# A change to a kernel

A Trainium2 kernel in raw Bass. Each change is traced through the code before it is run; then its result is given, and at the end why.

## The inputs

The reference program's inputs, by name, type and shape:

~~~text
x: float32 [4, 128, 64, 64]
L0_conv_dw_w: float32 [128, 1, 3, 3]
L0_conv_dw_b: float32 [128]
L0_conv_scale: float32 [1]
L0_conv_ln1_g: float32 [64]
L0_conv_ln1_b: float32 [64]
L0_conv_in_proj_w: float32 [256, 64]
L0_conv_conv_w: float32 [128, 1, 3, 3]
L0_conv_conv_b: float32 [128]
L0_conv_x_proj_w: float32 [4, 36, 128]
L0_conv_dt_w: float32 [4, 128, 4]
L0_conv_dt_b: float32 [4, 128]
L0_conv_A_logs: float32 [512, 16]
L0_conv_Ds: float32 [512]
L0_conv_out_norm_g: float32 [128]
L0_conv_out_norm_b: float32 [128]
L0_conv_out_proj_w: float32 [64, 128]
L0_conv_in_gamma: float32 [128]
L0_conv_in_beta: float32 [128]
L1_conv_ln0_g: float32 [128]
L1_conv_ln0_b: float32 [128]
L1_conv_ln1_g: float32 [128]
L1_conv_ln1_b: float32 [128]
L1_conv_ln2_g: float32 [128]
L1_conv_ln2_b: float32 [128]
L1_conv_W_out: float32 [128, 128]
L1_conv_W_whiten: float32 [128, 128]
L1_conv_W_key: float32 [512, 128]
L1_conv_W_recep: float32 [128, 128]
L1_conv_W_value: float32 [128, 512]
L2_conv_w_off: float32 [18, 64, 3, 3]
L2_conv_b_off: float32 [18]
L2_conv_w_def: float32 [64, 64, 3, 3]
L2_conv_b_def: float32 [64]
L2_conv_w_qkv: float32 [128, 64, 1, 1]
L2_conv_b_qkv: float32 [128]
L3_conv_kernel_td: float32 [128, 1, 9, 128]
L3_conv_kernel_dt: float32 [128, 1, 9, 128]
L3_conv_kernel_lr: float32 [128, 1, 9, 128]
L3_conv_kernel_rl: float32 [128, 1, 9, 128]
~~~

## The kernel

This version passes the check below. Parts that the changes do not touch are left out, as marked.

~~~python
from contextlib import ExitStack
import numpy as np
import concourse.bass as bass
from concourse import mybir
F32 = mybir.dt.float32
BF16 = mybir.dt.bfloat16
I32 = mybir.dt.int32
U32 = mybir.dt.uint32
ALU = mybir.AluOpType
ACT = mybir.ActivationFunctionType
AX_X = mybir.AxisListType.X
C = 128
# ... lines 13 to 15 left out
BANK = 512
NCH = L // BANK
ROWS = BANK // W
QUARTERS = 4
HP = H + 2
class Stage:
    FIRST = 110
    def __init__(self, nc, name, sems, first=FIRST):
        self.nc, self.first, self.count, self.held = nc, first, len(sems), ExitStack()
        self.sems = {s: self.held.enter_context(nc.semaphore(f"{name}_{s}", num=first + n))
                     for n, s in enumerate(sems)}
    def __getitem__(self, name):
        return self.sems[name]
    def end(self):
        self.nc.all_engine_barrier(sems_to_clear=range(self.first, self.first + self.count))
        self.held.close()
class LayerNorm:
    def __init__(self, st, banks, first, src, square, rstd, out, centre, avg, gain, bias, eps, name="", depth=2):
        self.st, self.banks, self.first, self.name, self.depth = st, banks, first, name, depth
        self.src, self.sq, self.rstd, self.out = src, square, rstd, out
        self.centre, self.avg, self.gain, self.bias, self.eps = centre, avg, gain, bias, eps
    def sem(self, what):
# ... lines 38 to 47 left out
        pe.matmul(self.cen(i), self.centre, self.part(self.src, i), start=True, stop=True)\
# ... lines 49 to 58 left out
    def act_log(self, act, i):
        act.wait_ge(self.sem("var"), i + 1)
        act.activation(self.part(self.rstd, i), self.var(i), ACT.Ln, bias=self.eps).then_inc(self.sem("logged"), 1)
    def act_exp(self, act, i):
        act.wait_ge(self.sem("logged"), i + 1)
        act.activation(self.part(self.rstd, i), self.part(self.rstd, i), ACT.Exp, scale=-0.5)\
# ... lines 65 to 68 left out
    def dve_scale(self, dve, i):
        dve.wait_ge(self.sem("rstd_done"), i + 1)
        dve.scalar_tensor_tensor(self.part(self.out, i), self.cen(i), self.gain, self.part(self.rstd, i),
                                 ALU.mult, ALU.mult).then_inc(self.sem("scaled"), 1)
# ... lines 73 to 81 left out
TABLES = "natural_log_exp_and_others"
# ... lines 83 to 85 left out
def load_quarters(sp, st, x, src, b):
    for q in range(QUARTERS):
        sp.dma_start(x[:, quarter(q)], src[bass.ts(b, C), quarter(q)]).then_inc(st[f"x_loaded_{q}"], 16)
def group_norm(st, x, xnorm_out, stats, mv, ps, gavg, eps):
    def vector(dve):
        for i in range(NCH):
            if i % (NCH // QUARTERS) == 0:
                dve.wait_ge(st[f"x_loaded_{i // (NCH // QUARTERS)}"], 16)
            last = dve.bn_stats(stats[:, i * 6:(i + 1) * 6], x[:, i * BANK:(i + 1) * BANK])
# ... lines 95 to 103 left out
        dve.scalar_tensor_tensor(mv[:, 4:5], mv[:, 3:4], mv[:, 3:4], mv[:, 1:2], ALU.mult, ALU.add)\
           .then_inc(st["gn_dve"], 1)
        dve.wait_ge(st["gn_act"], 2)
        dve.tensor_scalar(xnorm_out, x[:, :] if len(xnorm_out.shape) == 2 else
                          x[:, :].rearrange("p (h w) -> p h w", w=W),
                          mv[:, 2:3], mv[:, 6:7], ALU.subtract, ALU.mult).then_inc(st["gn_done"], 1)
# ... lines 110 to 114 left out
    def scalar(act):
        act.wait_ge(st["gn_pe"], 2)
        act.activation(mv[:, 5:6], ps[:, 0:1], ACT.Ln, bias=eps).then_inc(st["gn_act"], 1)
        act.wait_ge(st["gn_act"], 1)
        act.activation(mv[:, 6:7], mv[:, 5:6], ACT.Exp, scale=-0.5).then_inc(st["gn_act"], 1)
    return vector, tensor, scalar
GN_SEMS = LOAD_SEMS + ["gn_dve", "gn_pe", "gn_act", "gn_done"]
def layer0(nc, A, x_in, x_out):
    D = C // 2
    N = 16
    T = 1024
# ... lines 126 to 134 stand in the diff
        ident = sb("ident", [C, C])
        gavg = sb("gavg", [C, C])
        centre64 = sb("centre64", [C, C])
        avg64 = sb("avg64", [C, C])
        centre128 = sb("centre128", [C, C])
        avg128 = sb("avg128", [C, C])
        select = sb("select", [6 * N, 2 * N, C], BF16)
# ... lines 142 to 149 left out
        dt_comb = sb("dt_comb", [C, DIRS, C])
        dt_b = sb("dt_b", [C, DIRS])
        ds = sb("ds", [C, DIRS])
        ds_sum = sb("ds_sum", [C, 2])
        a_neg = sb("a_neg", [C, DIRS * N])
        eps = sb("eps", [C, 1])
        pad_y = sb("pad_y", [C, HP * HP])
        xd = sb("xd", [C, L])
        gate = sb("gate", [C, L])
        pad_t = sb("pad_t", [C, HP * HP])
        u = sb("u", [C, L])
# ... lines 161 to 171 stand in the diff
        mv = sb("mv", [C, 8])
        banks = ctx.enter_context(nc.psum_tensor("p0_banks", [C, 8, BANK], F32))
        delta, du = work[:, 0:2, :], work[:, 2:4, :]
        cv_taps, in_x, a_log = u[:, 0:6 * C], u[:, 6 * C:7 * C], u[:, 7 * C:7 * C + DIRS * N]
        xdt = u[0:4, 8 * C:12 * C].rearrange("p (k c) -> p k c", c=C)
# ... lines 177 to 182 stand in the diff
        g_pad = pad_y[:, :].rearrange("p (h w) -> p h w", w=HP)
        ln_pad = pad_t[:, :].rearrange("p (h w) -> p h w", w=HP)
        y_row = pad_y[:, 0:L]
        y_col = pad_t[:, 0:L]
        pieces = []
        for k in (0, 2, 1, 3):
            order = range(PIECES) if k < 2 else range(PIECES - 1, -1, -1)
            pieces += [(k, c * T) for c in order]
        G = len(pieces)
        def piece(i):
            return slice(i * BANK, (i + 1) * BANK)
# ... lines 194 to 196 left out
        st = Stage(nc, "l0w", ["loaded", "prep", "comb"])
        loads = [(ident, A["ident"]), (gavg, A["gavg"]), (centre64, A["centre64"]), (avg64, A["avg64"]),
                 (centre128, A["centre128"]), (avg128, A["avg128"]), (ut[0:6 * N, :], A["select"]),
                 (taps, A["l0_taps"]), (vecs, A["l0_vecs"]), (in_x, A["l0_in_x"]), (in_z, A["l0_in_z"]), (out_w, A["l0_out_w"]),
                 (bc_w, A["l0_bc_w"]), (xdt, A["l0_xdt"]), (dtw, A["l0_dtw"]), (dt_b, A["l0_dt_b"]),
                 (ds, A["l0_ds"]), (a_log, A["l0_a_log"]), (cv_taps, A["l0_cv_taps"])]
        with nc.Block() as block:
            @block.sync
            def _(sp):
                for dst, src in loads:
                    full = tuple(slice(None) for _ in dst.shape)
                    sp.dma_start(dst[full], src[full]).then_inc(st["loaded"], 16)
                sp.wait_ge(st["loaded"], 16 * len(loads))
            @block.scalar
            def _(act):
                act.wait_ge(st["loaded"], 16 * len(loads))
                act.activation(a_neg[:, :], a_log[:, :], ACT.Exp).then_inc(st["prep"], 1)
            @block.tensor
            def _(pe):
                pe.wait_ge(st["loaded"], 16 * len(loads))
                for k in range(DIRS):
# ... lines 218 to 221 left out
            def _(dve):
                dve.memset(eps[:, :], 1e-5)
                dve.wait_ge(st["loaded"], 16 * len(loads))
                for t in range(PE_TAPS):
                    dve.tensor_scalar(diag[:, t, :], ident[:, :], taps[:, t:t + 1], None, ALU.mult)
                for m in range(6):
                    dve.tensor_tensor(cv_w[:, m, :], in_x[:, :], cv_taps[:, m * C:(m + 1) * C], ALU.mult)
# ... lines 229 to 235 left out
        def image_stage(b):
# ... lines 237 to 241 left out
            with nc.Block() as block:
# ... lines 243 to 273 left out
                def _(act):
                    act.preload_act_table_set(TABLES)
# ... lines 276 to 282 left out
                def _(dve):
# ... lines 284 to 286 left out
                    for i in range(NCH + 2):
                        if i < NCH:
                            acc = u[:, piece(i)].rearrange("p (h w) -> p h w", w=W)
                            for t in range(PE_TAPS, 9):
                                if t == PE_TAPS:
                                    dve.tensor_scalar(acc, window(g_pad, i, t), taps[:, t:t + 1], vec(DW_B),
                                                      ALU.mult, ALU.add).then_inc(st["tap"], 1)
                                else:
                                    dve.wait_ge(st["tap"], i * (9 - PE_TAPS) + t - PE_TAPS)
                                    dve.scalar_tensor_tensor(acc, window(g_pad, i, t), taps[:, t:t + 1], acc,
                                                             ALU.mult, ALU.add).then_inc(st["tap"], 1)
# ... lines 298 to 304 left out
                    dve.scalar_tensor_tensor(xd[:, :], xd[:, :], vec(SCALE), xd[:, :], ALU.mult, ALU.add)\
                       .then_inc(st["gn_done"], 1)
            st.end()
        def bc_rows_of(g, part):
            k, at = pieces[g]
            c = at // T
# ... lines 311 to 323 stand in the diff
            def group_ps(q):
                return banks[:, 0:2, :] if q % 2 == 0 else banks[:, 6:8, :]
            def group_flat(q):
                return group_ps(q).rearrange("p a t -> p (a t)")
            with nc.Block() as block:
# ... lines 329 to 340 stand in the diff
                    pool.tensor_copy(out_cur[:, :], out_w[:, bass.ds(br, 1), :].rearrange("p a c -> p (a c)"))
                @block.vector
                def _(dve):
                    def rest(q):
# ... lines 345 to 351 stand in the diff
                        if q >= 2:
                            dve.wait_ge(stored[q % 2][2], 16 * (q // 2))
                        dve.tensor_tensor(split[:, q % 2, :], hs[:, q % 2, :], hi_mid[:, q % 2, 1, :],
                                          ALU.subtract).then_inc(st["lo"], 1)
                    def turn(q):
# ... lines 357 to 372 left out
                    turn(0)
                    turn(1)
                    rest(0)
                    turn(2)
                    low(0)
                    turn(3)
                    rest(1)
                    rest(2)
                    low(1)
                    rest(3)
                    low(2)
                    low(3)
                @block.tensor
                def _(pe):
                    def group(q):
                        src = (u if q < 2 else ut)
# ... lines 389 to 395 stand in the diff
                                last = pe.matmul(group_ps(q)[c * D:(c + 1) * D, j, :], bc_w[:, q // 2, :],
                                                 src[:, at:at + BANK], start=True, stop=True)
                        last.then_inc(st["bc"], 1)
                    for i in range(NCH):
# ... lines 400 to 421 left out
                def _(act):
# ... lines 423 to 425 left out
                    def silu(i):
                        act.wait_ge(st["conv"], i + 1)
                        act.activation(u[:, piece(i)], banks[:, 4 + i % 2, :], ACT.Silu, bias=vec(CONV_B))\
                           .then_inc(st["u_done"], 1)
                    def high_copy(q):
                        act.activation(ln_pad[D:C, 1 + q * QR:1 + (q + 1) * QR, 0:W],
# ... lines 432 to 441 stand in the diff
                            act.wait_ge(stored[q % 2][1], 16 * (q // 2))
                        act.activation(hi_mid[:, q % 2, 1, :], hs[:, q % 2, :], ACT.Copy).then_inc(st["mid"], 1)
                    act.wait_ge(st["border"], 1)
                    for q in range(Q):
                        high_copy(q)
                        gate_z(2 * q)
                        gate_z(2 * q + 1)
# ... lines 449 to 475 stand in the diff
                return x.rearrange("p a t -> p (a t)")
            def src(g, lo=0, n=T):
                k, at = pieces[g]
# ... lines 479 to 615 stand in the diff
                        y = (y_row if k % 2 == 0 else y_col)[:, at:at + T]
                        dve.wait_ge(st["y_done"], N * (g + 1))
                        if k < 2:
                            dve.scalar_tensor_tensor(y, src(g), ds_sum[:, k:k + 1], flat(y_ps), ALU.mult, ALU.add)\
                               .then_inc(st["y_kept"], 1)
                        else:
                            dve.tensor_tensor(y, y, flat(y_ps), ALU.add).then_inc(st["y_kept"], 1)
                    soft_sum(0)
# ... lines 624 to 672 stand in the diff
            norm = LayerNorm(st, banks, 0, y_row, square, rstd, u, centre128[:, :], avg128[:, :], vec(ON_G), None,
                             eps[:, :], depth=3)
            with nc.Block() as block:
                @block.sync
# ... lines 677 to 680 left out
                def _(dve):
# ... lines 682 to 686 left out
                    for i in range(NCH + 2):
                        if i < NCH:
                            norm.dve_scale(dve, i)
                            dve.wait_ge(st["scaled"], i + 1)
                            dve.scalar_tensor_tensor(u[:, piece(i)], u[:, piece(i)], vec(ON_B),
                                                     gate[:, piece(i)], ALU.add, ALU.mult).then_inc(st["gated"], 1)
# ... lines 693 to 697 left out
                def _(act):
                    act.preload_act_table_set(TABLES)
# ... lines 700 to 719 left out
        def finish_stage(b):
            st = Stage(nc, "l0e", LOAD_SEMS + ["dve", "logged", "std", "scaled", "leaky", "sum", "stored"])
            with nc.Block() as block:
                @block.sync
                def _(sp):
                    load_quarters(sp, st, u, x_in, b)
                    for q in range(QUARTERS):
                        sp.wait_ge(st["sum"], q + 1)
                        sp.dma_start(x_out[bass.ts(b, C), quarter(q)], u[:, quarter(q)]).then_inc(st["stored"], 16)
                    sp.wait_ge(st["stored"], 16 * QUARTERS)
                @block.scalar
                def _(act):
                    act.preload_act_table_set(TABLES)
                    act.wait_ge(st["dve"], 2)
                    act.activation(mv[:, 5:6], mv[:, 1:2], ACT.Ln, bias=eps[:, :]).then_inc(st["logged"], 1)
                    act.wait_ge(st["logged"], 1)
                    act.activation(mv[:, 6:7], mv[:, 5:6], ACT.Exp, scale=-0.5).then_inc(st["std"], 1)
                    act.wait_ge(st["dve"], 4)
                    for q in range(QUARTERS):
                        act.activation(xd[:, quarter(q)], xd[:, quarter(q)], ACT.Identity, scale=mv[:, 7:8],
                                       bias=mv[:, 4:5]).then_inc(st["scaled"], 1)
                @block.vector
                def _(dve):
# ... lines 743 to 754 left out
                    for q in range(QUARTERS):
                        dve.wait_ge(st["scaled"], q + 1)
                        dve.scalar_tensor_tensor(xd[:, quarter(q)], xd[:, quarter(q)], 0.01, xd[:, quarter(q)],
                                                 ALU.mult, ALU.max).then_inc(st["leaky"], 1)
                        dve.wait_ge(st["leaky"], q + 1)
                        dve.wait_ge(st[f"x_loaded_{q}"], 16)
                        dve.tensor_tensor(u[:, quarter(q)], u[:, quarter(q)], xd[:, quarter(q)], ALU.add)\
                           .then_inc(st["sum"], 1)
# ... lines 763 to 770 left out
def layer1(nc, A, x_in, x_out):
    HB = 4
    with ExitStack() as ctx:
        def sb(name, shape, dt=F32):
            return ctx.enter_context(nc.sbuf_tensor("s1_" + name, shape, dt))
# ... lines 776 to 797 left out
        banks = ctx.enter_context(nc.psum_tensor("p1_banks", [C, 8, BANK], F32))
# ... lines 799 to 802 left out
        st = Stage(nc, "l1w", ["loaded", "comb"])
# ... lines 804 to 806 left out
        with nc.Block() as block:
            @block.sync
            def _(sp):
                for dst, src in loads:
                    full = tuple(slice(None) for _ in dst.shape)
                    sp.dma_start(dst[full], src[full]).then_inc(st["loaded"], 16)
                sp.wait_ge(st["loaded"], 16 * len(loads))
            @block.tensor
            def _(pe):
                pe.wait_ge(st["loaded"], 16 * len(loads))
# ... lines 817 to 826 left out
        class Sigmoid:
# ... lines 828 to 831 left out
            def act_abs(self, act, i):
                act.activation(sig[:, piece(i)], self.src(i), ACT.Abs).then_inc(self.st["abs_done"], 1)
            def act_exp_abs(self, act, i):
                act.wait_ge(self.st["abs_done"], i + 1)
                act.activation(sig[:, piece(i)], sig[:, piece(i)], ACT.Exp, scale=-1.0)\
                   .then_inc(self.st["exp_done"], 1)
            def act_log_sum(self, act, i):
                act.wait_ge(self.st["exp_done"], i + 1)
                act.activation(sig[:, piece(i)], sig[:, piece(i)], ACT.Ln, bias=1.0).then_inc(self.st["log_done"], 1)
            def dve_logsig(self, dve, i):
                dve.wait_ge(self.st["log_done"], i + 1)
                dve.scalar_tensor_tensor(sig[:, piece(i)], self.src(i), 0.0, sig[:, piece(i)], ALU.min,
                                         ALU.subtract).then_inc(self.st["logsig"], 1)
# ... lines 845 to 999 left out
def layer2(nc, A, x_in, x_out):
    D = C // 2
    HD = C // 4
    TAPS = 9
    PAIRS = (TAPS + 1) // 2
    TILES = L // C
# ... lines 1006 to 1012 left out
    with ExitStack() as ctx:
        def sb(name, shape, dt=F32):
            return ctx.enter_context(nc.sbuf_tensor("s2_" + name, shape, dt))
        ident = sb("ident", [C, C])
# ... lines 1017 to 1037 left out
        index = sb("index", [C, TILES * TAPS], I32)
# ... lines 1039 to 1054 left out
        banks = ctx.enter_context(nc.psum_tensor("p2_banks", [C, 8, BANK], F32))
# ... lines 1056 to 1062 left out
        st = Stage(nc, "l2w", ["loaded"])
# ... lines 1064 to 1108 left out
        def corner_stage():
# ... lines 1110 to 1113 left out
            with nc.Block() as block:
                @block.tensor
                def _(pe):
# ... lines 1117 to 1123 left out
                    for q in range(2):
                        for m in range(6):
                            dy, dx = m // 2, 2 * (m % 2)
                            for j in range(4):
                                row = (4 * q + j) * ROWS + dy
# ... lines 1129 to 1149 left out
                def _(act):
# ... lines 1151 to 1160 left out
                    for i in range(NCH):
                        act.wait_ge(st["z"], i + 1)
                        act.activation(out[D:D + HD, piece(i)], banks[D:D + HD, 2 + i % 2, :], ACT.Gelu,
                                       bias=vecs[D:D + HD, 2:3]).then_inc(st["z_done"], 1)
# ... lines 1165 to 1173 left out
                def _(dve):
                    count = [0]
                    def done(instruction):
# ... lines 1177 to 1196 left out
                    flat = index_f[:, :, :].rearrange("p t k -> p (t k)")
# ... lines 1198 to 1211 left out
        def split_stage():
# ... lines 1213 to 1215 left out
            with nc.Block() as block:
# ... lines 1217 to 1224 left out
                def _(act):
# ... lines 1226 to 1231 left out
                    def hi(n):
# ... lines 1233 to 1235 left out
                    def mid(n):
                        p, w, a = dst(n)
                        act.wait_ge(st["rest"], n + 1)
                        rows = slice(D, C) if n % 2 == 0 else slice(HD, D)
                        act.activation(a[rows, p], w[rows], ACT.Copy).then_inc(st["mid"], 1)
# ... lines 1241 to 1248 left out
                def _(dve):
                    def rest(n):
# ... lines 1251 to 1256 left out
                        dve.tensor_tensor(w, w, a[:, p], ALU.subtract).then_inc(st["rest"], 1)
# ... lines 1258 to 1273 left out
        def deform_stage(b):
# ... lines 1275 to 1279 left out
            AHEAD = 3
            with nc.Block() as block:
                @block.gpsimd
                def _(pool):
                    for t in range(TILES):
                        if t >= 2:
                            pool.wait_ge(st["weighed"], t - 1)
                        for k in range(TAPS):
                            at = t * TAPS + k
# ... lines 1289 to 1329 left out
                def _(pe):
# ... lines 1331 to 1348 left out
                    for t in range(TILES):
# ... lines 1350 to 1352 left out
                        for m in range(PAIRS):
                            n = C if 2 * m + 1 < TAPS else D
                            bank, at = 2 * (t % 2) + m // 4, (m % 4) * C
# ... lines 1356 to 1370 left out
                def _(act):
                    def gelu(i):
                        act.wait_ge(st["conv"], GROUP * (i + 1))
                        act.activation(out[0:D, piece(i)], banks[0:D, CONV, :], ACT.Gelu,
                                       bias=vecs[0:D, 3:4]).then_inc(st["gelu"], 1)
# ... lines 1376 to 1480 left out
def layer3(nc, A, x_in, x_out):
    TAPS = 9
# ... lines 1483 to 1488 left out
        def sb(name, shape, dt=F32):
            return ctx.enter_context(nc.sbuf_tensor("s3_" + name, shape, dt))
# ... lines 1491 to 1498 left out
        banks = ctx.enter_context(nc.psum_tensor("p3_banks", [C, 8, BANK], F32))
        st = Stage(nc, "l3w", ["loaded"])
# ... lines 1501 to 1572 left out
        st = Stage(nc, "l3d", ["turned"])
# ... lines 1574 to 1617 left out
def constants():
    ident = np.eye(C, dtype=np.float32)
    select = np.zeros((96, 32, C), np.float32)
# ... lines 1621 to 1625 left out
def l0_layout(inputs):
    def g(name):
        return np.asarray(inputs["L0_conv_" + name])
    D = C // 2
# ... lines 1630 to 1659 left out
def l2_layout(inputs):
    def g(name):
        return np.asarray(inputs["L2_conv_" + name])
    D, HD = C // 2, C // 4
# ... lines 1664 to 1709 left out
~~~

## The check

Each version is built for the chip and then run in the instruction-level simulator with its race detector on. The run must end, and the outputs must be finite and agree with the reference within bounds. A version can fail by a data race, a semaphore race, a deadlock, NaN or inf, wrong values, a read of memory that it has not written, or a refusal by the build. The simulator fills memory that was never written with NaN and refuses most reads of bytes that still belong to an earlier tile. The race detector takes semaphore waits and drains, with what follows from them, as order. Queue order serves between TensorE's matmuls and transposes, except in the row-tile case below; on another engine it does not order a compute instruction's write after an earlier compute instruction's read, whatever the distance. It also counts as data races, when nothing orders them, two engines on one PSUM bank and 32-partition quadrant, reads included; two matmuls from different row tiles of one tiling mode into one bank and quadrant; and two Pool instructions in which different Q7 cores both read or both write the same 16 partitions, the cores being counted from each operand's start partition. A wait on an engine's compute instruction covers its earlier compute instructions. Most reads of SBUF or PSUM bytes last written under another tensor's name are refused, padding included.

## Change 1, to the kernel above

~~~diff
--- before.py
+++ after.py
@@ -126,9 +126,11 @@
     PIECES = L // T
     DIRS = 4
     PROD_BUFS = 4
+    C_BUFS = 4
     PE_TAPS = 4
     normed = nc.dram_tensor("normed", [D, L], F32).ap()
     bc_parts = nc.dram_tensor("bc_parts", [DIRS * 3 * C, T], BF16).ap()
+    bc_rows = nc.dram_tensor("bc_rows", [DIRS * C, T], F32).ap()
     with ExitStack() as ctx:
         def sb(name, shape, dt=F32):
             return ctx.enter_context(nc.sbuf_tensor("s0_" + name, shape, dt))
@@ -161,11 +163,10 @@
         ut = sb("ut", [C, L])
         work = sb("work", [C, 4, T])
         split = sb("split", [C, 2, T], BF16)
-        hi_mid = sb("hi_mid", [C, 2, 2, T], BF16)
-        temp = sb("temp", [C, 2, BANK])
-        dbu = sb("dbu", [C, 3, T])
+        dbu = sb("dbu", [C, 2, T])
+        dbu_pool = sb("dbu_pool", [C, 3, T])
         hs = sb("hs", [C, 3, T])
-        cs = sb("cs", [C, 3, T])
+        cs = sb("cs", [C, C_BUFS, T])
         prod = sb("prod", [C, PROD_BUFS, T])
         carry = sb("carry", [C, N])
         stats = sb("stats", [C, NCH * 6])
@@ -177,6 +178,7 @@
         dtw = u[0:4, 12 * C:16 * C].rearrange("p (k c) -> p k c", c=C)
         rstd = work[:, :, :].rearrange("p a t -> p (a t)")
         square = prod[:, :, :].rearrange("p a t -> p (a t)")
+        hi_mid = dbu[:, :, :].rearrange("p a t -> p (a t)").bitcast(BF16).rearrange("p (q a t) -> p q a t", q=2, a=2)
         DW_B, CONV_B, SCALE, LN_G, LN_B, ON_G, ON_B, IN_G, IN_B = range(9)
         def vec(i):
             return vecs[:, i:i + 1]
@@ -311,13 +313,19 @@
             group = k % 2 * 2 + c // 2
             first = (group * 3 + part) * C + c % 2 * D + k // 2 * 2 * N
             return bc_parts[first:first + 2 * N, :]
+        def c_row_of(g, n):
+            k, at = pieces[g]
+            c = at // T
+            row = (k % 2 * 2 + c // 2) * C + c % 2 * D + k // 2 * 2 * N + N + n
+            return bc_rows[row:row + 1, :].to_broadcast([C, T])
         def branch_stage(br):
             st = Stage(nc, "l0b", ["border", "low", "high", "z", "z_done", "conv", "u_done", "ut_done",
-                                   "bc", "hi", "rest", "mid", "lo",
+                                   "bc", "hi", "rest", "mid", "lo", "kept", "kept_stored_0", "kept_stored_1",
                                    "hi_stored_0", "mid_stored_0", "lo_stored_0",
                                    "hi_stored_1", "mid_stored_1", "lo_stored_1"])
             stored = [[st["hi_stored_0"], st["mid_stored_0"], st["lo_stored_0"]],
                       [st["hi_stored_1"], st["mid_stored_1"], st["lo_stored_1"]]]
+            kept_stored = [st["kept_stored_0"], st["kept_stored_1"]]
             Q = 4
             QR, QL = H // Q, L // Q
             GROUPS = DIRS
@@ -329,12 +337,14 @@
                 @block.sync
                 def _(sp):
                     for q in range(GROUPS):
+                        sp.wait_ge(st["kept"], q + 1)
+                        sp.dma_start(bc_rows[q * C:(q + 1) * C, :], cs[:, q % 2, :]).then_inc(kept_stored[q % 2], 16)
                         parts = (("hi", hi_mid[:, q % 2, 0, :]), ("mid", hi_mid[:, q % 2, 1, :]), ("lo", split[:, q % 2, :]))
                         for p, (done, part) in enumerate(parts):
                             sp.wait_ge(st[done], q + 1)
                             sp.dma_start(bc_parts[(q * 3 + p) * C:(q * 3 + p + 1) * C, :], part)\
                               .then_inc(stored[q % 2][p], 16)
-                    for done in stored[0] + stored[1]:
+                    for done in stored[0] + stored[1] + kept_stored:
                         sp.wait_ge(done, 16 * GROUPS // 2)
                 @block.gpsimd
                 def _(pool):
@@ -345,7 +355,7 @@
                         dve.wait_ge(st["hi"], q + 1)
                         if q >= 2:
                             dve.wait_ge(st["lo"], q - 1)
-                        dve.tensor_tensor(hs[:, q % 2, :], group_flat(q), hi_mid[:, q % 2, 0, :], ALU.subtract)\
+                        dve.tensor_tensor(hs[:, q % 2, :], cs[:, q % 2, :], hi_mid[:, q % 2, 0, :], ALU.subtract)\
                            .then_inc(st["rest"], 1)
                     def low(q):
                         dve.wait_ge(st["mid"], q + 1)
@@ -389,7 +399,7 @@
                         if q == 2:
                             pe.wait_ge(st["ut_done"], Q)
                         if q >= 2:
-                            pe.wait_ge(st["rest"], q - 1)
+                            pe.wait_ge(st["kept"], q - 1)
                         for j in range(2):
                             for c in range(2):
                                 at = (2 * (q % 2) + c) * T + j * BANK
@@ -432,10 +442,16 @@
                                        ut[0:D, q * QL:(q + 1) * QL].rearrange("p (h w) -> p h w", w=W),
                                        ACT.Copy).then_inc(st["high"], 1)
                     def hi(q):
+                        act.wait_ge(st["kept"], q + 1)
+                        if q >= 2:
+                            act.wait_ge(stored[q % 2][0], 16 * (q // 2))
+                        act.activation(hi_mid[:, q % 2, 0, :], cs[:, q % 2, :], ACT.Copy).then_inc(st["hi"], 1)
+                    def keep(q):
                         act.wait_ge(st["bc"], q + 1)
                         if q >= 2:
-                            act.wait_ge(stored[q % 2][0], 16 * (q // 2))
-                        act.activation(hi_mid[:, q % 2, 0, :], group_flat(q), ACT.Copy).then_inc(st["hi"], 1)
+                            act.wait_ge(st["rest"], q - 1)
+                            act.wait_ge(kept_stored[q % 2], 16 * (q // 2))
+                        act.activation(cs[:, q % 2, :], group_flat(q), ACT.Copy).then_inc(st["kept"], 1)
                     def mid(q):
                         act.wait_ge(st["rest"], q + 1)
                         if q >= 2:
@@ -449,27 +465,46 @@
                     for i in range(NCH):
                         silu(i)
                         if i == 6:
+                            keep(0)
                             hi(0)
+                    keep(1)
                     mid(0)
                     hi(1)
+                    keep(2)
+                    mid(1)
                     hi(2)
-                    mid(1)
+                    keep(3)
+                    mid(2)
                     hi(3)
-                    mid(2)
                     mid(3)
             st.end()
         def scan_stage():
             st = Stage(nc, "l0c", [
-                "split_even", "split_odd",
-                "dt_ready", "dt_copied", "abs_done", "exp_done", "ln_done", "delta_done", "du_done",
-                "b_ready", "dbu_done", "da_done", "scan_done", "c_ready", "c_copied",
+                "split_even", "split_odd", "c_0", "c_1", "c_2", "c_3",
+                "v_ready", "v_copied", "abs_done", "exp_done", "ln_done", "delta_done", "du_done",
+                "b_ready", "b_copied", "dbu_done", "dbu_pool_done", "da_done", "scan_done",
                 "carried", "prod_done", "y_done", "y_kept"])
-            b_ps, c_ps = banks[:, 0:2, :], banks[:, 2:4, :]
-            y_ps, da_ps = banks[:, 4:6, :], banks[:, 6:8, :]
+            b_ps, da_ps, y_ps = banks[:, 0:2, :], [banks[:, 2:4, :], banks[:, 4:6, :]], banks[:, 6:8, :]
+            split_loaded = [st["split_even"], st["split_odd"]]
+            c_loaded = [st[f"c_{n}"] for n in range(C_BUFS)]
+            S = G * N
+            ON_POOL = (2, 5, 8, 11, 14)
+            EARLY = 1.5
+            V_AT = 4.5
+            SOFT_AT = 5
+            SUM_AT = 10
+            KEEP_AT = 4
+            AHEAD = 3
             LAG = 4
-            KEEP_AT = 2
-            SOFT = 6
-            DT_AT = 4
+            def on_pool(s):
+                return s % N in ON_POOL
+            dve_steps = [s for s in range(S) if not on_pool(s)]
+            dve_until = [sum(1 for n in range(s + 1) if not on_pool(n)) for s in range(S)]
+            pool_until = [sum(1 for n in range(s + 1) if on_pool(n)) for s in range(S)]
+            turns = sorted([(s - EARLY if on_pool(s) else s, "b", s) for s in range(S)]
+                           + [(N * g + V_AT, "v", g + 1) for g in range(G - 1)])
+            def turns_between(lo, hi):
+                return [n for n, turn in enumerate(turns) if lo < turn[0] <= hi]
             def half_of(half):
                 return slice(half * BANK, (half + 1) * BANK)
             def flat(x):
@@ -479,137 +514,158 @@
                 return (u if k % 2 == 0 else ut)[:, at + lo:at + lo + n]
             def ordered(x, g):
                 return x[:, ::-1] if pieces[g][0] >= 2 else x
-            loaded = [st["split_even"], st["split_odd"]]
+            def dbu_of(s):
+                return dbu_pool[:, (pool_until[s] - 1) % 3, :] if on_pool(s) else dbu[:, (dve_until[s] - 1) % 2, :]
             with nc.Block() as block:
                 @block.sync
                 def _(sp):
-                    for g in range(G):
+                    def load_split(g):
                         if g >= 2:
-                            sp.wait_ge(st["c_ready"], N * (g - 1))
+                            sp.wait_ge(st["b_ready"], N * (g - 1))
                         for part in range(3):
                             sp.dma_start(split[part * 2 * N:(part + 1) * 2 * N, g % 2, :], bc_rows_of(g, part))\
-                              .then_inc(loaded[g % 2], 16)
+                              .then_inc(split_loaded[g % 2], 16)
+                    load_split(0)
+                    for s in range(S):
+                        g, n = s // N, s % N
+                        if s >= C_BUFS:
+                            sp.wait_ge(st["prod_done"], s - C_BUFS + 1)
+                        sp.dma_start(cs[:, s % C_BUFS, :], c_row_of(g, n)).then_inc(c_loaded[s % C_BUFS], 16)
+                        if n == 0 and g + 1 < G:
+                            load_split(g + 1)
                 @block.tensor
                 def _(pe):
-                    def project(g, weights, done):
+                    def delta_rows(g):
                         for j in range(2):
-                            last = pe.matmul(c_ps[0:weights.shape[1], j, :], weights, src(g, j * BANK, BANK),
+                            last = pe.matmul(b_ps[:, j, :], dt_comb[:, pieces[g][0], :], src(g, j * BANK, BANK),
                                              start=True, stop=True)
-                        last.then_inc(done, 1)
-                    def dt_rows(g):
-                        project(g, dt_comb[:, pieces[g][0], :], st["dt_ready"])
-                    def spread(out, g, row, done):
-                        for j in range(2):
-                            last = pe.matmul(out[:, j, :], select[:, row, :],
-                                             split[0:6 * N, g % 2, j * BANK:(j + 1) * BANK], start=True, stop=True)
-                        last.then_inc(done, 1)
+                        last.then_inc(st["v_ready"], 1)
                     def spread_b(s):
                         g, n = s // N, s % N
-                        if n == 0:
-                            pe.wait_ge(loaded[g % 2], 48 * (g // 2 + 1))
-                        if s >= 1:
-                            pe.wait_ge(st["dbu_done"], s)
-                        spread(b_ps, g, n, st["b_ready"])
-                    def prepare(s):
+                        for j in range(2):
+                            last = pe.matmul(b_ps[:, j, :], select[:, n, :], split[0:6 * N, g % 2, half_of(j)],
+                                             start=True, stop=True)
+                        last.then_inc(st["b_ready"], 1)
+                    def b_ps_free(at):
+                        if at == 0:
+                            pe.wait_ge(st["v_copied"], 1)
+                            return
+                        key, what, n = turns[at - 1]
+                        if what == "v":
+                            pe.wait_ge(st["v_copied"], n + 1)
+                        elif on_pool(n):
+                            pe.wait_ge(st["b_copied"], pool_until[n])
+                        else:
+                            pe.wait_ge(st["dbu_done"], dve_until[n])
+                    def take(at):
+                        key, what, n = turns[at]
+                        b_ps_free(at)
+                        if what == "v":
+                            delta_rows(n)
+                        else:
+                            if n % N == 0:
+                                pe.wait_ge(split_loaded[n // N % 2], 48 * (n // N // 2 + 1))
+                            spread_b(n)
+                    def sum_y(s):
                         g, n = s // N, s % N
-                        if s >= 1:
-                            pe.wait_ge(st["c_copied"], s)
-                        if n == DT_AT and g + 1 < G:
-                            dt_rows(g + 1)
-                    def spread_c(s):
-                        g, n = s // N, s % N
-                        if n == DT_AT and g + 1 < G:
-                            pe.wait_ge(st["dt_copied"], g + 2)
-                        spread(c_ps, g, N + n, st["c_ready"])
-                    def sum_y(s, j):
-                        g, n = s // N, s % N
-                        if j == 0:
-                            pe.wait_ge(st["prod_done"], s + 1)
-                            if n == 0 and g >= 1:
-                                pe.wait_ge(st["y_kept"], g)
-                        last = pe.matmul(y_ps[:, j, :], ident[:, :], prod[:, s % PROD_BUFS, j * BANK:(j + 1) * BANK],
-                                         start=(n == 0), stop=(n == N - 1))
-                        if j == 1:
-                            last.then_inc(st["y_done"], 1)
-                    dt_rows(0)
-                    pe.wait_ge(st["dt_copied"], 1)
-                    for s in range(G * N + LAG):
-                        after_c = s < G * N and (s - LAG) % N < N - 1
-                        if s < G * N:
-                            spread_b(s)
-                            prepare(s)
+                        pe.wait_ge(st["prod_done"], s + 1)
+                        if n == 0 and g >= 1:
+                            pe.wait_ge(st["y_kept"], g)
+                        for j in range(2):
+                            last = pe.matmul(y_ps[:, j, :], ident[:, :], prod[:, s % PROD_BUFS, half_of(j)],
+                                             start=(n == 0), stop=(n == N - 1))
+                        last.then_inc(st["y_done"], 1)
+                    delta_rows(0)
+                    for at in turns_between(-2, 1):
+                        take(at)
+                    for s in range(S + LAG):
+                        for at in turns_between(s + 1, s + 2):
+                            take(at)
                         if s >= LAG:
-                            sum_y(s - LAG, 0)
-                            if not after_c:
-                                sum_y(s - LAG, 1)
-                        if s < G * N:
-                            spread_c(s)
-                        if s >= LAG and after_c:
-                            sum_y(s - LAG, 1)
+                            sum_y(s - LAG)
                 @block.scalar
                 def _(act):
-                    def soft_v(g):
+                    def copy_v(g):
                         k = pieces[g][0]
-                        act.wait_ge(st["dt_ready"], g + 1)
+                        act.wait_ge(st["v_ready"], g + 1)
                         if g >= 2:
-                            act.wait_ge(st["du_done"], g - 1)
-                        act.activation(delta[:, g % 2, :], flat(c_ps), ACT.Identity, bias=dt_b[:, k:k + 1])\
-                           .then_inc(st["dt_copied"], 1)
-                    def soft_abs(g, half):
-                        if half == 0:
-                            act.wait_ge(st["dt_copied"], g + 1)
-                            if g >= 1:
-                                act.wait_ge(st["delta_done"], g)
-                        act.activation(temp[:, half], delta[:, g % 2, half_of(half)], ACT.Abs)\
-                           .then_inc(st["abs_done"], 1)
-                    def soft_exp(g, half):
-                        act.wait_ge(st["abs_done"], 2 * g + half + 1)
-                        act.activation(temp[:, half], temp[:, half], ACT.Exp, scale=-1.0).then_inc(st["exp_done"], 1)
-                    def soft_ln(g, half):
-                        act.wait_ge(st["exp_done"], 2 * g + half + 1)
-                        act.activation(temp[:, half], temp[:, half], ACT.Ln, bias=1.0).then_inc(st["ln_done"], 1)
-                    soft = [(f, half) for f in (soft_abs, soft_exp, soft_ln) for half in range(2)]
-                    def copy_c(s):
-                        act.wait_ge(st["c_ready"], s + 1)
-                        if s >= 3:
-                            act.wait_ge(st["prod_done"], s - 2)
-                        act.activation(cs[:, s % 3, :], flat(c_ps), ACT.Copy).then_inc(st["c_copied"], 1)
-                    act.preload_act_table_set(TABLES)
-                    soft_v(0)
-                    for f, half in soft:
-                        f(0, half)
-                    copy_c(0)
-                    for s in range(G * N):
+                            act.wait_ge(st["dbu_done"], (N - len(ON_POOL)) * (g - 1))
+                            act.wait_ge(st["dbu_pool_done"], len(ON_POOL) * (g - 1))
+                        act.activation(du[:, g % 2, :], flat(b_ps), ACT.Identity, bias=dt_b[:, k:k + 1])\
+                           .then_inc(st["v_copied"], 1)
+                    def copy_b(s):
+                        at = pool_until[s] - 1
+                        act.wait_ge(st["b_ready"], sum(1 for key, what, n in turns[:turns.index((s - EARLY, "b", s))]
+                                                       if what == "b") + 1)
+                        if at >= 3:
+                            act.wait_ge(st["scan_done"], pool_steps[at - 3] + 1)
+                        act.activation(dbu_of(s), flat(b_ps), ACT.Copy).then_inc(st["b_copied"], 1)
+                    def soft_abs(g):
+                        act.wait_ge(st["v_copied"], g + 1)
+                        act.activation(delta[:, g % 2, :], du[:, g % 2, :], ACT.Abs).then_inc(st["abs_done"], 1)
+                    def soft_exp(g):
+                        act.wait_ge(st["abs_done"], g + 1)
+                        act.activation(delta[:, g % 2, :], delta[:, g % 2, :], ACT.Exp, scale=-1.0)\
+                           .then_inc(st["exp_done"], 1)
+                    def soft_ln(g):
+                        act.wait_ge(st["exp_done"], g + 1)
+                        act.activation(delta[:, g % 2, :], delta[:, g % 2, :], ACT.Ln, bias=1.0)\
+                           .then_inc(st["ln_done"], 1)
+                    soft = (soft_abs, soft_exp, soft_ln)
+                    pool_steps = [s for s in range(S) if on_pool(s)]
+                    def decay(s):
                         g, n = s // N, s % N
                         k = pieces[g][0]
                         if n == 0:
                             act.wait_ge(st["delta_done"], g + 1)
+                        if s >= 2:
+                            act.wait_ge(st["scan_done"], s - 1)
+                        act.activation(flat(da_ps[s % 2]), delta[:, g % 2, :], ACT.Exp,
+                                       scale=a_neg[:, k * N + n:k * N + n + 1]).then_inc(st["da_done"], 1)
+                    def carry_on(s):
+                        end = 0 if pieces[s // N][0] >= 2 else T - 1
+                        act.wait_ge(st["scan_done"], s + 1)
+                        act.activation(carry[:, s % N:s % N + 1], hs[:, s % 3, end:end + 1], ACT.Copy)\
+                           .then_inc(st["carried"], 1)
+                    def take(at):
+                        key, what, n = turns[at]
+                        if what == "v":
+                            copy_v(n)
+                        elif on_pool(n):
+                            copy_b(n)
+                    act.preload_act_table_set(TABLES)
+                    copy_v(0)
+                    for f in soft:
+                        f(0)
+                    decay(0)
+                    for at in turns_between(-2, 1):
+                        take(at)
+                    for s in range(S):
+                        g, n = s // N, s % N
+                        if s + 1 < S:
+                            decay(s + 1)
                         if s >= 1:
-                            act.wait_ge(st["scan_done"], s)
-                        act.activation(flat(da_ps), delta[:, g % 2, :], ACT.Exp,
-                                       scale=a_neg[:, k * N + n:k * N + n + 1]).then_inc(st["da_done"], 1)
-                        if g + 1 < G:
-                            if n == DT_AT - 1:
-                                soft_v(g + 1)
-                        if s + 1 < G * N:
-                            copy_c(s + 1)
-                        if g + 1 < G and 0 <= n - DT_AT < SOFT:
-                            f, half = soft[n - DT_AT]
-                            f(g + 1, half)
+                            carry_on(s - 1)
+                        for at in turns_between(s + 1, s + 2):
+                            take(at)
+                        if g + 1 < G and 0 <= n - SOFT_AT < len(soft):
+                            soft[n - SOFT_AT](g + 1)
+                    carry_on(S - 1)
                 @block.vector
                 def _(dve):
                     def soft_sum(g):
-                        dve.wait_ge(st["ln_done"], 2 * g + 2)
-                        dve.scalar_tensor_tensor(delta[:, g % 2, :], delta[:, g % 2, :], 0.0, flat(temp),
+                        dve.wait_ge(st["ln_done"], g + 1)
+                        dve.scalar_tensor_tensor(delta[:, g % 2, :], du[:, g % 2, :], 0.0, delta[:, g % 2, :],
                                                  ALU.max, ALU.add).then_inc(st["delta_done"], 1)
                     def times_b(s):
-                        g, n = s // N, s % N
-                        dve.wait_ge(st["b_ready"], s + 1)
+                        g, n, at = s // N, s % N, dve_until[s] - 1
+                        dve.wait_ge(st["b_ready"], sum(1 for key, what, m in turns[:turns.index((s, "b", s))]
+                                                       if what == "b") + 1)
                         if n == 0:
                             dve.wait_ge(st["du_done"], g + 1)
-                        if s >= 3:
-                            dve.wait_ge(st["scan_done"], s - 2)
-                        dve.tensor_tensor(dbu[:, s % 3, :], du[:, g % 2, :], flat(b_ps), ALU.mult)\
+                        if at >= 2:
+                            dve.wait_ge(st["scan_done"], dve_steps[at - 2] + 1)
+                        dve.tensor_tensor(dbu_of(s), du[:, g % 2, :], flat(b_ps), ALU.mult)\
                            .then_inc(st["dbu_done"], 1)
                     def keep_y(g):
                         k, at = pieces[g]
@@ -624,49 +680,59 @@
                     dve.wait_ge(st["delta_done"], 1)
                     dve.tensor_tensor(du[:, 0, :], delta[:, 0, :], src(0), ALU.mult).then_inc(st["du_done"], 1)
                     times_b(0)
-                    for s in range(G * N):
+                    for s in range(S):
                         g, n = s // N, s % N
-                        if s + 1 < G * N:
+                        if s + 1 < S and not on_pool(s + 1):
                             times_b(s + 1)
                         if n == KEEP_AT and g >= 1:
                             keep_y(g - 1)
                         dve.wait_ge(st["da_done"], s + 1)
-                        dve.wait_ge(st["dbu_done"], s + 1)
+                        if on_pool(s):
+                            dve.wait_ge(st["dbu_pool_done"], pool_until[s])
+                        else:
+                            dve.wait_ge(st["dbu_done"], dve_until[s])
                         if s >= 3:
                             dve.wait_ge(st["prod_done"], s - 2)
                             dve.wait_ge(st["carried"], s - 2)
                         first = g % PIECES == 0
                         if not first:
                             dve.wait_ge(st["carried"], s - N + 1)
-                        dve.tensor_tensor_scan(ordered(hs[:, s % 3, :], g), ordered(flat(da_ps), g),
-                                               ordered(dbu[:, s % 3, :], g),
+                        dve.tensor_tensor_scan(ordered(hs[:, s % 3, :], g), ordered(flat(da_ps[s % 2]), g),
+                                               ordered(dbu_of(s), g),
                                                0.0 if first else carry[:, n:n + 1], ALU.mult, ALU.add)\
                            .then_inc(st["scan_done"], 1)
-                        if g + 1 < G:
-                            if n == DT_AT + SOFT:
-                                soft_sum(g + 1)
+                        if g + 1 < G and n == SUM_AT:
+                            soft_sum(g + 1)
                     keep_y(G - 1)
                 @block.gpsimd
                 def _(pool):
                     def times_u(g):
                         pool.wait_ge(st["delta_done"], g + 1)
-                        if g >= 2:
-                            pool.wait_ge(st["dbu_done"], N * (g - 1))
                         pool.tensor_tensor(du[:, g % 2, :], delta[:, g % 2, :], src(g), ALU.mult)\
                             .then_inc(st["du_done"], 1)
-                    for s in range(G * N):
-                        g, n = s // N, s % N
-                        end = 0 if pieces[g][0] >= 2 else T - 1
+                    def times_b(s):
+                        g = s // N
+                        pool.wait_ge(st["b_copied"], pool_until[s])
+                        pool.wait_ge(st["du_done"], g + 1)
+                        pool.tensor_tensor(dbu_of(s), dbu_of(s), du[:, g % 2, :], ALU.mult)\
+                            .then_inc(st["dbu_pool_done"], 1)
+                    def times_c(s):
                         pool.wait_ge(st["scan_done"], s + 1)
-                        pool.tensor_copy(carry[:, n:n + 1], hs[:, s % 3, end:end + 1]).then_inc(st["carried"], 1)
-                        pool.wait_ge(st["c_copied"], s + 1)
+                        pool.wait_ge(c_loaded[s % C_BUFS], 16 * (s // C_BUFS + 1))
                         if s >= PROD_BUFS:
                             pool.wait_ge(st["y_done"], s - PROD_BUFS + 1)
-                        pool.tensor_tensor(prod[:, s % PROD_BUFS, :], hs[:, s % 3, :], cs[:, s % 3, :], ALU.mult)\
+                        pool.tensor_tensor(prod[:, s % PROD_BUFS, :], hs[:, s % 3, :], cs[:, s % C_BUFS, :], ALU.mult)\
                             .then_inc(st["prod_done"], 1)
-                        if g + 1 < G:
-                            if n == DT_AT + SOFT:
-                                times_u(g + 1)
+                    for s in range(AHEAD):
+                        if on_pool(s):
+                            times_b(s)
+                    for s in range(S):
+                        g, n = s // N, s % N
+                        times_c(s)
+                        if s + AHEAD < S and on_pool(s + AHEAD):
+                            times_b(s + AHEAD)
+                        if g + 1 < G and n == SUM_AT:
+                            times_u(g + 1)
             st.end()
         def output_stage():
             st = Stage(nc, "l0d", ln_sems() + ["y_sum", "gated", "out", "added", "ln_loaded"])
~~~

### Trace

1. The diff in order.
   - Constants and DRAM: `C_BUFS = 4`, and DRAM `bc_rows` [512, 1024] fp32.
   - SBUF: `hi_mid` and `temp` go, `dbu` has 2 slots, `dbu_pool` [C,3,T] is new, `cs` has 4 slots. `hi_mid` becomes a BF16 view of `dbu`.
   - `c_row_of`: a broadcast row of `bc_rows`.
   - Branch stage: `kept`, `kept_stored_*`, a store of `cs` by SP, `rest` and `hi` read `cs`, PE waits on `kept`, ACT gains `keep`.
   - Scan stage: b_ps is banks 0-1, da_ps is 2-3 and 4-5, y_ps is 6-7. A `turns` list orders B rows and delta rows through b_ps. C rows come by DMA, carries move to ACT, and part of the B products move to Pool.

2. Space. Per partition, minus 8192 (`hi_mid`), minus 4096 (`temp`), minus 4096 (`dbu`), plus 12288 (`dbu_pool`), plus 4096 (`cs`): zero. The view has 2·1024·4 = 8192 B = 4096 BF16 = 2·2·1024, so the shape fits, and its bytes stay under the `dbu` name. The scan writes each `dbu` slot whole in `times_b` before reading it.

3. Does `c_row_of` name the right row? Group q writes partition c·D + column of `bc_w[:, q // 2, :]`, and q = (k%2)·2 + c//2. `c_row_of` uses the same group, c%2·D, k//2·2N, then N+n. For k=3, c=3, n=15: 3·128+64+32+16+15 = 511, the last row. It matches the offset of `bc_rows_of`, where C rows used select row N+n.

4. Can branch slots be overwritten early? `keep(2)` rewrites cs[0], whose readers are `hi(0)`, `rest(0)` and the store. It waits `rest` >= 1, and `rest(0)` waited `hi` >= 1, so both compute reads are covered; `kept_stored[0]` >= 16 covers the DMA. The q=2 store follows `kept` >= 3, so that 16 comes from one DMA. `hi(2)` rewrites hi_mid[0,0], whose reader `rest(0)` was covered in `keep(2)`. `mid(2)` waits `rest` >= 3, and `rest(2)` waited `lo` >= 1, covering `low(0)`. PE group 2 rewrites banks 0-1 after `kept` >= 1, and `keep` is now the only reader of those banks shown.

5. Does the new ACT order close a cycle? ACT: keep0, hi0, keep1, mid0, hi1, keep2, mid1, hi2, keep3, mid2, hi3, mid3. DVE: turn0, turn1, rest0, turn2, low0, turn3, rest1, rest2, low1, rest3, low2, low3. `keep(2)` needs bc 3, hence turn 3, which stands before `rest(1)`. `mid(1)` needs `rest(1)`, which needs `hi(1)`, earlier. `rest(2)` needs hi2 and lo 1. `keep(3)` needs rest 2 and PE group 3 with `kept` >= 2. `mid(2)` needs `rest(2)`; `hi(3)` follows; `rest(3)` needs lo 2, and `low(1)` needs mid 2, earlier. The sequence completes. Final SP waits are 32 each, two stores per semaphore. The bodies of `turn` and the PE loop are left out.

6. The turn list: b0, b2(.5), b1(1), b3(3), b5(3.5), b4(4), v1(4.5), b6, b8, b7, ..., b15, b16, b18(16.5), b17. No two keys tie. `times_b(1)` waits `b_ready` >= 3, `copy_b(2)` >= 2 and `times_b(4)` >= 6, matching PE order. Before b2, PE waits dbu_done 1; before b1, b_copied 1; before v1, dbu_done 4, which is steps 0,1,3,4; before b6, v_copied 2. Each b_ps use is released by its own consumer, so banks 0-1 have no collision.

7. Does the split load release its slot properly? The wait is `b_ready` >= 16(g-1). All turns of one piece precede the next piece's (15 before 16, 16.5), so 16 increments mean piece 0 is done. n=0 is first in its piece, so the 48·(g//2+1) wait covers b18 as well.

8. C loads. SP at s>=4 waits `prod_done` >= s-3, which is the product that read slot s%4; each slot has its own semaphore, value 16(s//4+1). The Trainium skill's DMA page warns that two DMAs in flight on one semaphore can satisfy a wait early; here a second starts only after Pool consumed the first. The DRAM rows were stored, waited for and fenced by `st.end()`.

9. da_ps: `decay(s)` waits `scan_done` >= s-1, so scan s-2 has left that pair of banks. hs: scan s waits prod_done and carried >= s-2, covering both readers of slot s%3. carry: `carry_on(s)` writes after scan s read the old value.

10. dbu slots. DVE index 2 (s=3) waits `scan_done` >= 1; s=4 waits 2. ACT index 3 (s=11) waits `scan_done` >= 3, that is scan 2, and scan 2 waited `dbu_pool_done` 1. Across a piece boundary the global `pool_steps` keeps the same rule.

11. du and delta now hold raw v and scratch. `copy_v(2)` overwrites du[0] after dbu_done 11 and dbu_pool_done 5, all readers of piece 0. `soft_abs(2)` has no wait for old delta readers: does anything order it? The decays of piece 0 precede scans already seen through `carry_on` (scan_done >= 21 by s=21), and the product of delta with u precedes the dbu counts. `soft_sum` reads du before `times_u`, through delta_done. The removed Pool wait on dbu_done is therefore replaced by the one in `copy_v`. `du_done` has increments from DVE and Pool, but Pool's first follows delta_done 2, which follows DVE's own wait on du_done 1.

12. Deadlock around step s. At loop s, Pool's `times_b(s+3)` needs `copy_b(s+3)` at ACT loop s, which needs scan s-1 and the B turn after `times_b(s+1)`; that stands before scan s on DVE. Scan s needs product s-3, which needs y sum s-7 at PE loop s-3; turns there reach key s-1 and need ACT loop s-3, hence scan s-4. At s=20, `keep_y(0)` needs y_done 16 from PE loop 19, whose v2 turn needs `times_b(20)` at DVE loop 19, earlier. `sum_y(16)` at PE loop 20 needs y_kept 1, afterwards. `times_b(16)` needs du_done 2 from Pool loop 10, which needs soft_ln at ACT loop 7. At s=16 SP blocks on b_ready 16, reached by PE loop 13. No cycle.

13. Tail and legality. b255 is taken at PE loop 253, the y sums run to loop 259, and `carry_on(255)` is last. Pool touches only SBUF, all from partition 0, so the same cores see the same partitions. DVE has at most one PSUM tensor in each new form. Softplus is max(v,0) + ln(1+exp(-|v|)).

14. Weighing: no fault stands. The riskiest new access is ACT's reuse of delta and du in `soft_abs` and `copy_v`; the lines `act.wait_ge(st["dbu_pool_done"], len(ON_POOL) * (g - 1))` and its `dbu_done` twin close it. What remains is the builder's handling of the bitcast view and the left-out lines. The forecast is a pass.

Verdict before the run: it passes the check (chance of passing: 84 in 100).

### Result

The version passed the check. It also gave the right result on a Trainium2 chip.

## Why change 1 passed

A near version failed with a data race:

~~~text
PsumBankConflict: PSUM bank conflict (core 0): DVE READ(p0_banks) and the earlier Activation READ(p0_banks) both use PSUM bank 0, partitions 0-31, and nothing orders them: the earlier instruction is Activation instruction #48 and engine DVE is only synchronized with Activation instructions through #47.
Prior Instruction I-767 : ACT Activation out=[dt.float32@s0_cs_set:[[4096, 128], [1, 1024]]] in=[dt.float32@p0_banks_set:[[4096, 128], [1, 1024]], 0, 1, 0] func=ActivationFunctionType.Copy  update:S[l0b_kept]++1
[cut]
~~~

From that version to this one:

~~~diff
--- before.py
+++ after.py
@@ -356,5 +356,5 @@
                         if q >= 2:
                             dve.wait_ge(st["lo"], q - 1)
-                        dve.tensor_tensor(hs[:, q % 2, :], group_flat(q), hi_mid[:, q % 2, 0, :], ALU.subtract)\
+                        dve.tensor_tensor(hs[:, q % 2, :], cs[:, q % 2, :], hi_mid[:, q % 2, 0, :], ALU.subtract)\
                            .then_inc(st["rest"], 1)
                     def low(q):
@@ -400,5 +400,4 @@
                             pe.wait_ge(st["ut_done"], Q)
                         if q >= 2:
-                            pe.wait_ge(st["rest"], q - 1)
                             pe.wait_ge(st["kept"], q - 1)
                         for j in range(2):
@@ -444,10 +443,12 @@
                                        ACT.Copy).then_inc(st["high"], 1)
                     def hi(q):
+                        act.wait_ge(st["kept"], q + 1)
+                        if q >= 2:
+                            act.wait_ge(stored[q % 2][0], 16 * (q // 2))
+                        act.activation(hi_mid[:, q % 2, 0, :], cs[:, q % 2, :], ACT.Copy).then_inc(st["hi"], 1)
+                    def keep(q):
                         act.wait_ge(st["bc"], q + 1)
                         if q >= 2:
-                            act.wait_ge(stored[q % 2][0], 16 * (q // 2))
-                        act.activation(hi_mid[:, q % 2, 0, :], group_flat(q), ACT.Copy).then_inc(st["hi"], 1)
-                    def keep(q):
-                        if q >= 2:
+                            act.wait_ge(st["rest"], q - 1)
                             act.wait_ge(kept_stored[q % 2], 16 * (q // 2))
                         act.activation(cs[:, q % 2, :], group_flat(q), ACT.Copy).then_inc(st["kept"], 1)
@@ -465,15 +466,15 @@
                         silu(i)
                         if i == 6:
+                            keep(0)
                             hi(0)
-                            keep(0)
+                    keep(1)
                     mid(0)
                     hi(1)
-                    keep(1)
-                    hi(2)
                     keep(2)
                     mid(1)
-                    hi(3)
+                    hi(2)
                     keep(3)
                     mid(2)
+                    hi(3)
                     mid(3)
             st.end()
~~~

An easy place to break was the branch stage, where the fp32 copy in `keep` became another consumer of each projection group. Here `act.activation(cs[:, q % 2, :], group_flat(q), ACT.Copy)` in `keep` is the only printed read of a group's banks. `hi` and `rest` both read `cs[:, q % 2, :]`. `hi` waits on `kept`, and `rest` waits on `hi`. PE reuses the banks after `pe.wait_ge(st["kept"], q - 1)`.

In the near version ACT issued `hi(0)` then `keep(0)`, both reading `group_flat(0)`, while DVE's `rest(0)` also read `group_flat` and waited only for `hi`. The message says this: the earlier instruction is I-767, Activation #48, which updates `l0b_kept`. DVE is synchronized only through #47, likely `hi(0)`. Both are reads, on bank 0, partitions 0-31.

The rule is in the message and the check: two engines on one bank and quadrant conflict, reads included. The Trainium skill's PSUM page agrees and measured ACT-read against DVE-read as a collision on trn2, with mostly wrong data for the readers. The near version on a chip: not run. The change moves `rest` off PSUM and puts `keep` before `hi`, so the copy exists before either reader starts.

The trace in hindsight. The forecast was right. Step 4 decided it: "`keep` is now the only reader of those banks shown", with `rest` and `hi` on `cs`. Step 14 is false in part: "its `dbu_done` twin close it". Those counts, 11 and 5 for `copy_v(2)`, close the reuse of `du`. They do not cover the read of `delta` by decay 15. That is covered as step 11 says, by the wait in `carry_on`, with scan_done 21 reached before `soft_abs(2)` at s=21. The other recounted numbers hold, among them the space sum of zero, row 511, `b_ready` 3, 2 and 6, and PE loops 253 and 259. Step 5 rested on left-out bodies of `turn` and the PE loop. The pass settles that doubt and the bitcast view.

To carry over. When a change adds a consumer of a PSUM group, list every engine that reads those banks and check that a wait covers each pair, two reads included; a wait on an engine's earlier instruction does not cover the copy issued after it.
